# A change to a kernel

A Trainium2 kernel in raw Bass. Each change is traced through the code before it is run; then its result is given, and at the end why.

## The inputs

From the reference program:

~~~python
kernel_name = 'mk_seq_preln_d1_jaxref_r4_a006e2'
~~~

The reference program's inputs, by name, type and shape:

~~~text
L0_attn_x: float32 [2, 2048, 256]
L0_attn_wq: float32 [256, 256]
L0_attn_bq: float32 [256]
L0_attn_wk: float32 [256, 256]
L0_attn_bk: float32 [256]
L0_attn_wv: float32 [256, 256]
L0_attn_bv: float32 [256]
L0_attn_wo: float32 [256, 256]
L0_attn_bo: float32 [256]
L0_attn_w3d: float32 [3, 256]
L0_attn_b3d: float32 [3]
L0_ffn_gate_w: float32 [8, 256]
L0_ffn_gate_bias: float32 [8]
L0_ffn_w1: float32 [8, 256, 256]
L0_ffn_w3: float32 [8, 256, 256]
L0_ffn_w2: float32 [8, 256, 256]
L0_ffn_sw1: float32 [512, 256]
L0_ffn_sw3: float32 [512, 256]
L0_ffn_sw2: float32 [256, 512]
~~~

## The kernel

This version passes the check below. Parts that the changes do not touch are left out, as marked.

~~~python
import concourse.bass as bass
from concourse import mybir
from contextlib import ExitStack
P = 128
NB, S, D = 2, 2048, 256
NT = NB * S // P
TB = S // P
GT = 4
GB = TB // GT
KC = D // P
NX, TOPK = 8, 2
XW = D + NX
PW = 4 + NX
MW = XW + PW
VW = 2 * XW + 2
TRI = sum(S - P * k for k in range(TB))
KR = 32
NR = P
ONE_Q, ONE_K = 27, 29
NQ = 4
N_H, N_LH, N_LL, N_FQ, N_POS = 2, 4, 7, 14, 15
N_ACT, N_DVE = 10, 2
N_P = TB - GT + 2
N_LO = 4
NE = 8
NG = NT // GT
NS = 512
# ... lines 28 to 35 stand in the diff
H = 16
SCALE = 1.0 / (D // H) ** 0.5
EPS = 1e-5
f32 = mybir.dt.float32
f32r = mybir.dt.float32r
bf16 = mybir.dt.bfloat16
i32 = mybir.dt.int32
u32 = mybir.dt.uint32
ALU = mybir.AluOpType
ACT = mybir.ActivationFunctionType
AX = mybir.AxisListType
def wide_tile(T, i):
    return flat(T[:, bass.ds(i, 1), 0:XW])
def flat(ap):
    return ap.rearrange("p a n -> p (a n)")
def tile_of(T, i):
    return flat(T[:, bass.ds(i, 1), 0:D])
def attention_and_experts(nc, x, wv, bv, woT, bo, w3dT, b3d, gateT, gate_bias, wT, sw13T, sw2T, out):
    x_v = x.rearrange("b (t p) d -> p (b t) d", p=P)
    out_v = out.rearrange("b (t p) d -> p (b t) d", p=P)
    xs = nc.dram_tensor("slots_in", (NSLOT * P, RW), f32, kind="Internal").ap()
    ys = nc.dram_tensor("token_out", ((TOPK * NT + NSLOT) * P, D), f32, kind="Internal").ap()
    xs_p = xs.rearrange("(i p) d -> p i d", p=P)
    ys_p = ys.rearrange("(n p) d -> p n d", p=P)
    outer = ExitStack()
    X = outer.enter_context(nc.sbuf_tensor("X", [P, NT, XW], f32))
    st1 = outer.enter_context(nc.sbuf_tensor("st1", [P, NT, 6], f32))
    mv1 = outer.enter_context(nc.sbuf_tensor("mv1", [P, NT, 2], f32))
    ident = outer.enter_context(nc.sbuf_tensor("ident", [P, P], f32))
    eps_col = outer.enter_context(nc.sbuf_tensor("eps_col", [P, 1], f32))
    std1 = outer.enter_context(nc.sbuf_tensor("std1", [P, NT], f32))
    rstd1 = outer.enter_context(nc.sbuf_tensor("rstd1", [P, NT], f32))
    table = outer.enter_context(nc.sbuf_tensor("table", [P, 1], f32))
    before = outer.enter_context(nc.sbuf_tensor("before", [P, P], bf16))
# ... lines 70 to 73 left out
    tile_id = outer.enter_context(nc.sbuf_tensor("tile_id", [P, NSLOT], f32))
# ... lines 75 to 88 left out
    sw2_hi = outer.enter_context(nc.sbuf_tensor("sw2_hi", [P, MC, D], f32r))
    sw2_raw, sw2_lo = whole_and_low("sw2", [P, MC, D])
# ... lines 91 to 94 left out
    with ExitStack() as first:
        def of_choice(name, shape, dt=f32):
            return first.enter_context(nc.sbuf_tensor(name, shape, dt))
        of_choice("ahead_of_choice", [P, N_AT])
        logit = of_choice("logit", [P, NT, NX])
        score = of_choice("score", [P, NT, NX])
        pick = [of_choice(f"pick{k}", [P, NT, NX]) for k in range(TOPK)]
# ... lines 102 to 106 left out
    with ExitStack() as ctx:
        def sb(name, shape, dt=f32):
            return ctx.enter_context(nc.sbuf_tensor(name, shape, dt))
        def sem(name):
            return ctx.enter_context(nc.semaphore(name))
# ... lines 112 to 121 left out
        shift = sb("shift", [P, XW])
        w3_sq = sb("w3_sq", [P, KC, 3])
        reach = sb("reach", [P, 3])
# ... lines 125 to 127 left out
        no_row = sb("no_row", [P, NSLOT])
        one_zero = sb("one_zero", [P, TB, 2])
        st = sb("st", [P, TB, 6])
        mv = sb("mv", [P, TB, 2])
        std = sb("std", [P, TB])
        rstd = sb("rstd", [P, TB])
        VO = sb("VO", [P, TB, VW], f32r)
        pos = sb("pos", [P, TB, 3])
        pmax = sb("pmax", [P, 1])
        pbits = sb("pbits", [P, 1], i32)
        magic = sb("magic", [P, 1])
        hsum = sb("hsum", [P, TB, 3])
        l = sb("l", [P, TB, 3])
        terms = sb("terms", [P, TB, 9])
        t3 = sb("t3", [P, TB, 3])
        t3b = sb("t3b", [P, TB, 3])
        nrm = sb("nrm", [P, TB, 2])
        nrm2 = sb("nrm2", [P, TB, 2, 2])
        rden = sb("rden", [P, GT])
        with ExitStack() as first:
            def early(name, shape):
                return first.enter_context(nc.sbuf_tensor(name, shape, f32))
            wv_raw = early("wv_raw", [P, KC, D])
            woT_raw = early("woT_raw", [P, KC, D])
            FQ = early("FQ", [P, TB, P // KR, KR])
            FK = early("FK", [P, TB, P // KR, KR])
            wo_raw = early("wo_raw", [P, KC, D])
            bv_all = early("bv_all", [P, 2, KC, P])
            WoG = early("WoG", [P, KC, NX])
        E_hi = sb("E_hi", [P, NE, 512], f32r)
        E_lo = sb("E_lo", [P, NE, 512], f32r)
# ... lines 159 to 165 stand in the diff
        O_ps = (bank[4:8], bank[0:4])
        Q_ps = bank[0:4]
        N_ps = bank[4:8]
        s_x = [sem(f"s_x_group{g}") for g in range(GB)]
        s_zero = sem("s_zero")
        s_wv = sem("s_wv")
        s_wo = sem("s_wo")
        s_w3 = sem("s_w3")
        s_bcol = sem("s_bcol")
        s_b3 = sem("s_b3")
        s_bo = sem("s_bo")
        s_wst = sem("s_wst")
        s_wmv = sem("s_wmv")
        s_wot = sem("s_wot")
        s_wor = sem("s_wor")
        s_wog = sem("s_wog")
        s_wogr = sem("s_wogr")
        s_xg = sem("s_xg")
        s_st1 = sem("s_st1")
        s_mv1 = sem("s_mv1")
        s_xn0 = sem("s_xn0")
        s_t0 = sem("s_t0")
        s_h0 = sem("s_h0")
        s_lgc = sem("s_lgc")
        s_w = [sem(f"s_w{k}") for k in range(2)]
        s_shi = sem("s_shi")
        s_gate = sem("s_gate")
        s_std0 = sem("s_std0")
        s_rstd0 = sem("s_rstd0")
        s_re = sem("s_re")
        s_ex0 = sem("s_ex0")
# ... lines 197 to 202 left out
        s_cps = sem("s_cps")
# ... lines 204 to 214 left out
        s_xtl = sem("s_xtl")
# ... lines 216 to 222 left out
        s_c = sem("s_c")
        s_w3q = sem("s_w3q")
        s_rps = sem("s_rps")
        s_reach = sem("s_reach")
# ... lines 227 to 244 left out
        def shared_piece(w):
# ... lines 246 to 248 left out
            tiles = slice((w - n) * MC // 2, (w - n + 1) * MC // 2)
# ... lines 250 to 281 left out
        def _(sp):
# ... lines 283 to 291 left out
            for i in range(0, NSLOT, 9):
                w = min(9, NSLOT - i)
# ... lines 294 to 303 left out
        def _(pool):
# ... lines 305 to 312 left out
            pool.iota(no_row[:, :], pattern=[[P, NSLOT]], base=TOPK * NT * P, channel_multiplier=1,
# ... lines 314 to 318 left out
            for b in range(NB):
# ... lines 320 to 334 left out
                def add_shift(tiles):
                    for t in tiles:
                        pool.tensor_tensor(tile_of(X, b * TB + t), tile_of(X, b * TB + t), shift[:, 0:D], ALU.add)\
# ... lines 338 to 352 left out
                if b == 0:
                    pool.wait_ge(s_c, 1)
                    pool.wait_ge(s_bo, 16)
                    pool.tensor_tensor(shift[:, 0:D], shift[:, 0:D], bo_all[:, :], ALU.add).then_inc(s_shift, 1)
# ... lines 357 to 374 left out
                logits = X[:, b * TB:(b + 1) * TB, D:XW]
                pool.tensor_tensor(logits, logits, shift[:, D:XW].unsqueeze(1).to_broadcast([P, TB, NX]), ALU.add)\
# ... lines 377 to 383 left out
                if b == 0:
# ... lines 385 to 391 left out
                    pool.iota(tile_id[:, :], pattern=[[P, NSLOT]], base=0, channel_multiplier=0,
# ... lines 393 to 397 left out
        def _(act):
# ... lines 399 to 406 left out
            act.dma_start(bo_all[:, :], bo.rearrange("(a n) -> a n", a=1).to_broadcast([P, D])).then_inc(s_bo, 16)
            act.wait_ge(s_const, 11)
            act.activation(table[:, :], eps_col[:, :], ACT.Sqrt)
            for b in range(NB):
                def deviation(g0, n):
                    tiles = slice(g0 * GT, (g0 + n) * GT)
                    act.wait_ge(s_mv, TB * b + (g0 + n) * GT)
                    act.activation(std[:, tiles], mv[:, tiles, 1], ACT.Sqrt, bias=eps_col[:, 0:1]).then_inc(s_std, n)
                def group_hi(g):
                    for c in range(KC):
                        act.wait_ge(s_T, KC * (b * GB + g) + c + 1)
                        act.activation(XT_hi[:, g % 2, c, :], T_ps[g % 2][c][:, :], ACT.Copy).then_inc(s_xth, 1)
                def value_hi(g, j):
                    t = g * GT + j
                    act.wait_ge(s_vps[j % 2], 2 * (b * GB + g) + j // 2 + 1)
                    if g < GB - 1:
                        act.activation(X[:, b * TB + t, D:XW], V_ps[j][:, XW + 4:MW], ACT.Copy)
                    act.activation(VO[:, t, 0:XW], V_ps[j][:, 0:XW], ACT.Copy, scale=rstd[:, t:t + 1])\
                       .then_inc(s_voh, 1)
                group_hi(0)
                if b == 0:
                    deviation(0, 1)
                    group_hi(1)
                    for c in range(KC):
                        act.wait_ge(s_Mps, c + 1)
                        act.activation(M_hi[:, c, 0:XW], M_ps[c][:, 0:XW], ACT.Copy).then_inc(s_chi, 1)
                else:
                    deviation(0, GB)
                for g in range(GB):
                    if g + 1 < GB:
                        if b > 0 or g > 0:
# ... lines 438 to 452 stand in the diff
                                   ACT.Copy, scale=-2.0).then_inc(s_fka, 1)
                act.wait_ge(s_fz, 4 * (b + 1))
                act.wait_ge(s_f, N_POS * b + N_H)
                act.activation(FK[:, :, 0, 0:3], terms[:, :, 0:3], ACT.Copy, scale=-2.0).then_inc(s_fka, 1)
                act.activation(FQ[:, :, 0, 0:3], terms[:, :, 0:3], ACT.Copy).then_inc(s_fka, 1)
                key_terms(3, 2, 0)
                value_hi(GB - 1, 0)
                act.wait_ge(s_pos, N_P * b + N_P - 1)
                act.activation(X[:, b * TB + TB - GT:b * TB + TB, D:XW], P_ps[:, :, 4:PW], ACT.Copy).then_inc(s_xg, 1)
                act.wait_ge(s_f, N_POS * b + N_LH)
                key_terms(9, 3, 3)
                value_hi(GB - 1, 1)
                act.wait_ge(s_f, N_POS * b + N_LL)
                key_terms(18, 3, 6)
                value_hi(GB - 1, 2)
                value_hi(GB - 1, 3)
                act.wait_ge(s_part, 2)
                def turn_out(n):
                    kind, g = TURNS[n]
                    act.wait_ge(s_ft, len(TURNS) * b + n + 1)
                    if kind == "Q":
                        act.activation(QT[0:NR, columns(g)], F_ps[n % 4][0:NR, :], ACT.Copy).then_inc(s_fr, 1)
                    else:
                        act.activation(KTh[0:NR, columns(g)], F_ps[n % 4][0:NR, :], ACT.Copy,
                                       scale=part[0:NR, 0:1]).then_inc(s_fr, 1)
                        act.activation(KTl[0:NR, columns(g)], F_ps[n % 4][0:NR, :], ACT.Copy,
                                       scale=part[0:NR, 1:2]).then_inc(s_fr, 1)
                for n in range(N_FIRST):
                    if n not in BY_DVE:
                        turn_out(n)
                def high_part(n):
# ... lines 484 to 486 left out
                    act.activation(E_hi[:, n % NE, 0:w], blk, ACT.Copy).then_inc(s_eh_act, 1)
                def shared_hi(w):
                    raw, hi, _ = shared_piece(w)
                    act.wait_ge(s_w[w // (2 * KC)], 16)
                    act.activation(hi, raw, ACT.Copy).then_inc(s_shi, 1)
                rows = n = 0
                for half in halves:
                    for kt in range(GT * half[-1] + GT):
# ... lines 495 to 499 left out
                        act.activation(row, row, ACT.Sqrt).then_inc(s_dist, 1)
                    rows += GT * half[-1] + GT
                    if b + 1 == NB and rows == NROW:
                        act.wait_ge(s_mv1, TB)
                        act.activation(std1[:, 0:TB], mv1[:, 0:TB, 1], ACT.Sqrt, bias=eps_col[:, 0:1])\
                           .then_inc(s_std0, 1)
                    act.wait_ge(s_dist, b * NROW + rows)
                    for Q in half:
                        for kt in range(GT * Q + GT):
                            blk = block_of(Q, kt)[0]
                            act.activation(blk, blk, ACT.Exp, scale=-SCALE).then_inc(s_exp, 1)
# ... lines 511 to 522 left out
            act.activation(table[:, :], eps_col[:, :], ACT.Sqrt)
            for G in range(2):
                for c in range(KC):
                    act.wait_ge(s_t0, KC * G + c + 1)
                    act.activation(XT2_hi[:, G, c, :], N_ps[KC * G + c][:, :], ACT.Copy).then_inc(s_h0, 1)
        @block.vector
        def _(dve):
            dve.sem_inc(s_xtl, 2 * KC)
# ... lines 531 to 556 left out
            def group_lo(b, g):
                for c in range(KC):
                    dve.wait_ge(s_xth, KC * (b * GB + g) + c + 1)
                    dve.tensor_tensor(XT_lo[:, g % 2, c, :], T_ps[g % 2][c][:, :],
                                      XT_hi[:, g % 2, c, :].bitcast(f32), ALU.subtract).then_inc(s_xtl, 1)
            dve.wait_ge(s_const, 11)
            dve.tensor_copy(VO[:, :, XW:XW + 2], one_zero[:, :, :]).then_inc(s_M, 1)
# ... lines 564 to 581 left out
            dve.tensor_copy(M_hi[:, :, XW:MW], w3_raw[:, :, :]).then_inc(s_w3c, 1)
            dve.tensor_tensor(w3_sq[:, :, :], w3_raw[:, :, 0:3], w3_raw[:, :, 0:3], ALU.mult).then_inc(s_w3q, 1)
            dve.wait_ge(s_w3c, 2)
            dve.tensor_tensor(M_lo[:, :, XW:MW], w3_raw[:, :, :], M_hi[:, :, XW:MW].bitcast(f32), ALU.subtract)\
# ... lines 586 to 589 left out
            for c in range(KC):
                dve.wait_ge(s_chi, c + 1)
                dve.tensor_tensor(M_lo[:, c, 0:XW], M_ps[c][:, 0:XW], M_hi[:, c, 0:XW].bitcast(f32), ALU.subtract)\
                   .then_inc(s_M, 1)
            over_std(0, 0, 1)
            def scale_of_positions():
                dve.wait_ge(s_reach, 1)
                dve.wait_ge(s_b3, 16)
                dve.tensor_reduce(most[:, 0:1], reach[:, :], AX.X, ALU.max).then_inc(s_magic, 1)
# ... lines 599 to 601 left out
                dve.tensor_tensor(pmax[:, :], most[:, 0:1], most[:, 1:2], ALU.add).then_inc(s_magic, 1)
# ... lines 603 to 608 left out
            for b in range(NB):
                def value_lo(g, j):
                    t = g * GT + j
                    dve.wait_ge(s_voh, b * TB + t + 1)
                    dve.scalar_tensor_tensor(out=VO[:, t, XW + 2:VW], in0=V_ps[j][:, 0:XW], scalar=rstd[:, t:t + 1],
                                             in1=VO[:, t, 0:XW].bitcast(f32), op0=ALU.mult,
                                             op1=ALU.subtract).then_inc(s_vol, 1)
                for g in range(GB):
# ... lines 617 to 625 left out
                    for j in range(GT):
# ... lines 627 to 630 left out
                        dve.scalar_tensor_tensor(out=pos[:, t, :], in0=V_ps[j][:, XW:XW + 3], scalar=rstd[:, t:t + 1],
                                                 in1=b3_all[:, :], op0=ALU.mult, op1=ALU.add).then_inc(s_pos, 1)
# ... lines 633 to 646 left out
                dve.tensor_tensor(last, last, b3_all[:, :].unsqueeze(1).to_broadcast([P, GT, 3]), ALU.add)\
# ... lines 648 to 651 left out
                put(dve.tensor_scalar(hsum[:, :, :], pos[:, :, :], magic[:, 0:1], None, ALU.add))
# ... lines 653 to 662 left out
                put(dve.scalar_tensor_tensor(out=t3b[:, :, :], in0=h, scalar=2.0, in1=l[:, :, :],
                                             op0=ALU.mult, op1=ALU.add))
# ... lines 665 to 668 left out
                put(dve.tensor_reduce(nrm[:, :, 0], t3[:, :, :], AX.X, ALU.add))
# ... lines 670 to 672 left out
                put(dve.tensor_reduce(nrm[:, :, 1], t3b[:, :, :], AX.X, ALU.add))
# ... lines 674 to 708 left out
                def finish(Q, j):
# ... lines 710 to 715 left out
                    dve.reciprocal(rden[:, j:j + 1], O_ps[Q % 2][j][:, XW:XW + 1]).then_inc(s_rd, 1)
# ... lines 717 to 720 left out
                    dve.scalar_tensor_tensor(out=wide_tile(X, t), in0=O_ps[Q % 2][j][:, 0:XW], scalar=rden[:, j:j + 1],
                                             in1=wide_tile(X, t), op0=ALU.mult, op1=ALU.add).then_inc(s_x1, 1)
# ... lines 723 to 734 left out
                PK = [pick[k][:, 0:TB, :] for k in range(TOPK)]
# ... lines 736 to 741 left out
                def choice_of_batch0(n):
                    if n == 16:
# ... lines 744 to 747 left out
                        done(dve.tensor_tensor(L, X[:, 0:TB, D:XW], over_e(rstd1), ALU.mult))
# ... lines 749 to 751 left out
                    if n == 21:
# ... lines 753 to 755 left out
                        done(dve.tensor_reduce(red[:, 0:TB], TM, AX.X, ALU.add))
                        done(dve.reciprocal(red2[:, 0:TB], red[:, 0:TB]))
                    if n == 22:
                        done(dve.tensor_tensor(SC, TM, over_e(red2), ALU.mult))
                        done(dve.tensor_tensor(BI, SC, over_t(gbias), ALU.add))
# ... lines 761 to 764 left out
                    if n == 28:
                        done(dve.tensor_tensor(PK[0], over_t(rank), over_e(red2), ALU.is_equal))
                        done(dve.tensor_scalar(X[:, 0:TB, FIRST], red2[:, 0:TB], -1.0, float(NX), ALU.mult, ALU.add))
                        done(dve.scalar_tensor_tensor(out=BI, in0=PK[0], scalar=-3.0e38, in1=BI,
                                                      op0=ALU.mult, op1=ALU.add))
# ... lines 770 to 773 left out
                    if n == 31:
                        done(dve.tensor_tensor(PK[1], over_t(rank), over_e(red2), ALU.is_equal))
                        done(dve.tensor_tensor(CH, PK[0], PK[1], ALU.add))
                    if n == 32:
                        done(dve.tensor_tensor(TM, PK[1], SC, ALU.mult))
                        done(dve.tensor_reduce(X[:, 0:TB, W1], TM, AX.X, ALU.add))
                    if n == 33:
                        done(dve.tensor_tensor(TM, PK[0], SC, ALU.mult))
                        done(dve.tensor_reduce(X[:, 0:TB, DW], TM, AX.X, ALU.add))
# ... lines 783 to 828 left out
        def _(pe):
            pe.sem_inc(s_eb, NE)
            pe.wait_ge(s_const, 11)
            def group_transpose(b, g):
                G = b * GB + g
                pe.wait_ge(s_x[g], 16 * b + 16)
                for c in range(KC):
                    pe.wait_ge(s_xtl, KC * G + c + 1)
# ... lines 837 to 840 left out
            def positions(b):
                g = GB - 1
                G = b * GB + g
                pe.wait_ge(s_xtl, KC * G + 3 * KC)
                for j in range(GT):
                    tok = slice(j * P, (j + 1) * P)
                    for c in range(KC):
                        hi, lo = XT_hi[:, g % 2, c, tok], XT_lo[:, g % 2, c, tok]
                        pe.matmul(P_ps[:, j, :], hi, M_hi[:, c, XW:MW], start=(c == 0), stop=False)
                        pe.matmul(P_ps[:, j, :], hi, M_lo[:, c, XW:MW], start=False, stop=False)
                        mm = pe.matmul(P_ps[:, j, :], lo, M_hi[:, c, XW:MW], start=False, stop=(c == KC - 1))
                mm.then_inc(s_pps, 1)
            def values(b, g, tiles):
                G = b * GB + g
                pe.wait_ge(s_xtl, KC * G + 3 * KC)
                for j in tiles:
                    pe.wait_ge(s_vol, GT * G + j + 1)
                    tok = slice(j * P, (j + 1) * P)
                    w = MW if g < GB - 1 else XW
# ... lines 860 to 880 left out
            for c in range(KC):
                mm = pe.matmul(w3_ps, mean_of[:, :], w3_raw[:, c, :], start=(c == 0), stop=(c == KC - 1))
            mm.then_inc(s_w3m, 1)
            group_transpose(0, 1)
            value_weights(1)
            pe.wait_ge(s_wor, 1)
            pe.wait_ge(s_w3c, 1)
            for cd in range(KC):
                for cn in range(KC):
                    mm = pe.matmul(wog_ps[:, cd * NX:(cd + 1) * NX], wo_raw[:, cn, cd * P:(cd + 1) * P],
                                   w3_raw[:, cn, 4:PW], start=(cn == 0), stop=(cn == KC - 1))
            mm.then_inc(s_wog, 1)
            pe.wait_ge(s_wogr, 1)
            for ci in range(KC):
                for cd in range(KC):
                    mm = pe.matmul(M_ps[ci][:, D:XW], wv_raw[:, cd, ci * P:(ci + 1) * P], WoG[:, cd, :],
                                   start=(cd == 0), stop=(cd == KC - 1))
                mm.then_inc(s_Mps, 1)
            def constants():
                pe.wait_ge(s_bv, 2)
                for cd in range(KC):
                    pe.matmul(c_ps, bv_all[:, 0, cd, :], woT_raw[:, cd, :], start=(cd == 0), stop=(cd == KC - 1))
                for cd in range(KC):
                    pe.matmul(g_ps, bv_all[:, 0, cd, :], WoG[:, cd, :], start=(cd == 0), stop=False)
                for cn in range(KC):
                    mm = pe.matmul(g_ps, bv_all[:, 1, cn, :], w3_raw[:, cn, 4:PW], start=False, stop=(cn == KC - 1))
                mm.then_inc(s_cps, 1)
                pe.wait_ge(s_w3q, 1)
                for c in range(KC):
                    mm = pe.matmul(reach_ps, mean_of[:, :], w3_sq[:, c, :], start=(c == 0), stop=(c == KC - 1))
                mm.then_inc(s_rps, 1)
# ... lines 912 to 929 stand in the diff
                            pe.wait_ge(s_x1, b * TB + GT + j + 1)
                            values(b, 0, [j])
                    else:
                        if g + 1 < GB:
                            group_transpose(b, g + 1)
                        else:
                            positions(b)
                        values(b, g, range(GT))
                def copied(n):
                    pe.wait_ge(s_fr, N_ACT * b + copied_by_act(n))
                    pe.wait_ge(s_frd, N_DVE * b + copied_by_dve(n))
                def turn(n):
                    kind, g = TURNS[n]
                    pe.wait_ge(s_f, N_POS * b + (N_FQ if kind == "Q" else N_POS))
                    pe.wait_ge(s_fka, 5 * b + 5)
                    if n >= 4:
                        copied(n - 3)
                    F = FQ if kind == "Q" else FK
                    for j in range(GT):
                        mm = pe.transpose(F_ps[n % 4][0:NR, j * P:(j + 1) * P],
                                          F[:, g * GT + j, :, :].rearrange("p a n -> p (a n)"), ident[:, :])
                    mm.then_inc(s_ft, 1)
                for n in range(N_FIRST):
                    turn(n)
                first = len(halves[0])
                need = {(0, 0): 2, (1, 0): 3, (1, GT): 4, (2, 0): 6, (2, 2 * GT): 7, (3, 3 * GT): 8}
                for n, (Q, kt) in enumerate(sq_blocks):
                    if n < NQ:
                        pe.wait_ge(s_vol, GT + TB * b + TB - GT + n + 1)
                    if (Q, kt) in need:
                        copied(need[Q, kt])
# ... lines 961 to 968 left out
                for n, (Q, kt) in enumerate(blocks):
# ... lines 970 to 985 left out
                    for qt in range(q0, GT * Q + GT):
                        j = qt - GT * Q
                        if kt == 0:
                            pe.wait_ge(s_x1, b * TB + GT * Q + j + 1)
                        cols = slice((qt - q0) * P, (qt - q0 + 1) * P)
                        pe.matmul(O_ps[Q % 2][j][:, 0:XW + 2], E_hi[:, n % NE, cols], VO[:, kt, 0:XW + 2],
                                  start=(kt == 0), stop=False)
                        pe.matmul(O_ps[Q % 2][j][:, 0:XW], E_hi[:, n % NE, cols], VO[:, kt, XW + 2:VW],
                                  start=False, stop=False)
                        mm = pe.matmul(O_ps[Q % 2][j][:, 0:XW + 2], E_lo[:, n % NE, cols], VO[:, kt, 0:XW + 2],
                                       start=False, stop=(kt == qt))
                        if kt == qt and j < GT - 1:
                            mm.then_inc(s_acc, 1)
                    mm.then_inc(s_eb, 1)
    with ExitStack() as ctx:
        def sb(name, shape, dt=f32):
            return ctx.enter_context(nc.sbuf_tensor(name, shape, dt))
        def sem(name):
            return ctx.enter_context(nc.semaphore(name))
        mv, std, rstd = mv1, std1, rstd1
        XT_hi, XT_lo = XT2_hi, XT2_lo
        with ExitStack() as first:
            first.enter_context(nc.sbuf_tensor("rows_turned", [P, 3, 2 * KC * GT * P], f32))
            sg = first.enter_context(nc.sbuf_tensor("sg", [P, 2, GT * P], f32))
            h_hi = first.enter_context(nc.sbuf_tensor("h_hi", [P, 2, GT * P], f32r))
            with nc.sbuf_tensor("hf", [P, 2, GT * P], f32) as hf:
                pass
            h_lo = first.enter_context(nc.sbuf_tensor("h_lo", [P, 2, GT * P], f32r))
        XS = sb("XS", [P, 4, RW])
        XSN = sb("XSN", [P, 2, D])
        sr = sb("sr", [P, 2, D])
        hr = sb("hr", [P, 2, D])
        hT_hi = sb("hT_hi", [P, 2, KC, P], f32r)
# ... lines 1019 to 1037 stand in the diff
        n_f = sb("n_f", [P, NX])
        ends = sb("ends", [P, NX])
        base = sb("base", [P, NX])
        which = sb("which", [P, NSLOT])
        expert = sb("expert", [P, NSLOT], i32)
        with nc.sbuf_tensor("W_hi", [P, KC, NX, 3 * D], f32r) as W_hi:
            with nc.sbuf_tensor("W_raw", [P, KC, NX, 3 * D], f32) as W_raw:
                pass
            with nc.sbuf_tensor("W_lo", [P, KC, NX, 3 * D], f32r) as W_lo:
# ... lines 1047 to 1052 stand in the diff
        XT_ps, S_ps, HT_ps, Y_ps = bank[0:2], bank[2:4], bank[4:6], bank[6:8]
        s_home = sem("f_home")
        s_std = sem("f_std")
        s_rstd = sem("f_rstd")
        s_xn = sem("f_xn")
        s_T = sem("f_T")
        s_xth = sem("f_xth")
        s_xtl = sem("f_xtl")
        s_g = sem("f_g")
        s_u = sem("f_u")
        s_sg = sem("f_sg")
        s_hf = sem("f_hf")
        s_hh = sem("f_hh")
        s_hl = sem("f_hl")
# ... lines 1067 to 1072 stand in the diff
        s_slot = sem("f_slot")
        s_sc = [sem(f"f_sc{g}") for g in range(NG)]
        s_cols = sem("f_cols")
        s_sel = sem("f_sel")
        s_sn = sem("f_sn")
        s_wr = sem("f_wr")
        s_wrh = sem("f_wrh")
        s_wrl = sem("f_wrl")
        s_xs = [sem(f"f_xs{i}") for i in range(4)]
        s_xsT = sem("f_xsT")
        s_xsh = sem("f_xsh")
        s_xsl = sem("f_xsl")
        s_s1 = sem("f_s1")
        s_sr = sem("f_sr")
        s_hr = sem("f_hr")
        s_hT = sem("f_hT")
        s_hTh = sem("f_hTh")
        s_hTl = sem("f_hTl")
        s_s2 = sem("f_s2")
        s_ys = sem("f_ys")
        s_yst = [sem(f"f_yst{i}") for i in range(NYS)]
        s_yg = [sem(f"f_yg{g}") for g in range(NG)]
        s_meta = sem("f_meta")
        s_mt = sem("f_mt")
        s_y = sem("f_y")
        s_yy = sem("f_yy")
        s_out = sem("f_out")
        N_XTL = KC
        N_TURNED = 2
        N_EARLY = 4
        HALF = 6
        def place(G):
            return G % 2 if G < HALF else (G - HALF) % 2
        def group_to_add(n):
            return {2: [0], 3: [1], 4: [2], 5: [3, 4], 6: [5], 7: [6]}.get(n - MC * HALF, [])
        def pairs_to_add(n):
            return {1: [0], 2: [1], 3: [2], 4: [3, 4], 5: [5], 6: [6], 7: [7]}.get(n - MC * HALF, [])
        def rows_back(v):
            return 16 * len(range(v, NSLOT, NYS))
        block = ctx.enter_context(nc.Block())
        @block.sync
        def _(sp):
# ... lines 1115 to 1118 left out
            for g in range(NG):
                sp.wait_ge(s_sc[g], 16 * TOPK * GT)
            for k in range(4):
                sp.dma_start(XS[:, k, :], xs_p[:, k, :]).then_inc(s_xs[k], 16)
            for i in range(4, NSLOT):
# ... lines 1124 to 1128 left out
            for g in range(NG):
                for k in range(TOPK):
# ... lines 1131 to 1138 left out
        def _(pool):
# ... lines 1140 to 1144 left out
            def scatter(t, k):
                pool.indirect_dma_start(out=xs,
                                        out_offset=bass.IndirectOffsetOnAxis(ap=slot[k][:, t:t + 1], axis=0),
                                        in_=X[:, t, 0:RW], in_offset=None).then_inc(s_sc[t // GT], 16)
# ... lines 1149 to 1155 left out
            for t in range(GT, NT):
                if t % GT == 0 and t >= 2 * GT:
                    pool.wait_ge(s_sc[t // GT - 2], 16 * TOPK * GT)
                for k in range(TOPK):
                    scatter(t, k)
            def meta_of(i):
# ... lines 1162 to 1164 left out
                pool.tensor_tensor(home[:, i:i + 1], back[:, i:i + 1], row[:, HOME:HOME + 1], ALU.add).then_inc(s_meta, 1)
                pool.tensor_tensor(by_weight[:, i:i + 1], is_first[:, i:i + 1], row[:, DW:DW + 1], ALU.mult)\
                    .then_inc(s_meta, 1)
                pool.wait_ge(s_meta, 2 * i + 2)
                pool.tensor_copy(to_row[:, i:i + 1], home[:, i:i + 1]).then_inc(s_mt, 1)
                pool.tensor_tensor(by_weight[:, i:i + 1], by_weight[:, i:i + 1], row[:, W1:W1 + 1], ALU.add)\
# ... lines 1171 to 1174 left out
            for i in range(NSLOT):
                if i + 3 < NSLOT:
# ... lines 1177 to 1182 left out
        def _(act):
            act.sem_inc(s_ys, 2)
            act.sem_inc(s_xth, N_TURNED * KC)
            act.activation(std[:, TB:NT], mv[:, TB:NT, 1], ACT.Sqrt, bias=eps_col[:, 0:1]).then_inc(s_std, 1)
            act.activation(table[:, :], eps_col[:, :], ACT.Exp)
            def group_hi(G):
                for c in range(KC):
                    act.wait_ge(s_T, KC * G + c + 1)
                    act.activation(XT_hi[:, place(G), c, :], T_ps[c][:, :], ACT.Copy).then_inc(s_xth, 1)
# ... lines 1192 to 1196 left out
            def chunk_hi(n):
# ... lines 1198 to 1200 left out
                act.activation(h_hi[:, n % 2, :], hf[:, n % 2, :], ACT.Copy).then_inc(s_hh, 1)
            def shared(groups):
                for G in groups:
                    for n in range(MC * G, MC * G + MC):
                        gate_silu(n)
                        chunk_hi(n)
                        if n % MC == 2 and G + 1 in groups and G + 1 >= N_TURNED:
                            group_hi(G + 1)
                        w = n - MC
                        if w == 0:
                            act.wait_ge(s_wr, 16 * NX)
                        if 0 <= w < KC * NX:
                            act.activation(W_hi[:, w % KC, w // KC, :], W_raw[:, w % KC, w // KC, :],
                                           ACT.Copy).then_inc(s_wrh, 1)
# ... lines 1215 to 1217 left out
            def hidden_hi(i, v):
                act.wait_ge(s_hT, i + 1)
                act.activation(hT_hi[:, v, :, :], HT_ps[v][:, 0:D].rearrange("p (c n) -> p c n", c=KC), ACT.Copy)\
# ... lines 1221 to 1224 left out
            def tokens_hi(i, v):
                act.wait_ge(s_xsT, i + 1)
                act.activation(XST_hi[:, v, :, :], XT_ps[v][:, 0:D].rearrange("p (c n) -> p c n", c=KC), ACT.Copy)\
                   .then_inc(s_xsh, 1)
            def output(i, v):
# ... lines 1230 to 1233 left out
                act.activation(YS[:, i % NYS, :], Y_ps[v][:, 0:D], ACT.Copy, scale=by_weight[:, i:i + 1])\
                   .then_inc(s_ys, 1)
            for i in range(-3, NSLOT):
                if i + 3 < NSLOT:
                    tokens_hi(i + 3, (i + 3) % 2)
                if 0 <= i + 2 < NSLOT:
                    silu(i + 2, i % 2)
                if 0 <= i + 1 < NSLOT:
# ... lines 1242 to 1249 left out
        def _(dve):
            dve.sem_inc(s_xtl, N_XTL + N_TURNED * KC)
# ... lines 1252 to 1261 left out
            def group_lo(G):
                for c in range(KC):
                    dve.wait_ge(s_xth, KC * G + c + 1)
                    dve.tensor_tensor(XT_lo[:, place(G), c, :], T_ps[c][:, :], XT_hi[:, place(G), c, :].bitcast(f32),
                                      ALU.subtract).then_inc(s_xtl, 1)
# ... lines 1267 to 1286 left out
            PK = [pick[k][:, TB:NT, :] for k in range(TOPK)]
# ... lines 1288 to 1291 left out
            done(dve.tensor_tensor(L, X[:, TB:NT, D:XW], over_e(rstd), ALU.mult))
# ... lines 1293 to 1295 left out
            done(dve.tensor_reduce(r1, TM, AX.X, ALU.add))
            done(dve.reciprocal(r2, r1))
            done(dve.tensor_tensor(SC, TM, over_e(red2), ALU.mult))
            done(dve.tensor_tensor(BI, SC, over_t(gbias), ALU.add))
            for k in range(TOPK):
# ... lines 1301 to 1309 left out
                if k + 1 < TOPK:
                    hidden_low(0)
                    dve.tensor_scalar(X[:, TB:NT, FIRST], r2, -1.0, float(NX), ALU.mult, ALU.add).then_inc(s_cols, 1)
                    dve.wait_ge(s_cols, 1)
                    done(dve.scalar_tensor_tensor(out=BI, in0=PK[k], scalar=-3.0e38, in1=BI,
                                                  op0=ALU.mult, op1=ALU.add))
                    hidden_whole(1)
            done(dve.tensor_tensor(CH, PK[0], PK[1], ALU.add))
            assert step[0] == N_CHOSEN
            for k, out in ((1, X[:, TB:NT, W1]), (0, X[:, TB:NT, DW])):
                done(dve.tensor_tensor(TM, PK[k], SC, ALU.mult))
                done(dve.tensor_reduce(out, TM, AX.X, ALU.add))
            done(dve.tensor_tensor(X[:, TB:NT, DW], X[:, TB:NT, DW], X[:, TB:NT, W1], ALU.subtract))
            hidden_whole(2)
            dve.wait_ge(s_cnt, 1)
            done(dve.tensor_copy(total[:, :, :], C_ps[1].rearrange("p (t e) -> p e t", t=NT)))
            flat3 = [ap[:, :, :].rearrange("p e t -> p (e t)") for ap in (keep, total, upto)]
            done(dve.tensor_tensor_scan(out=flat3[2], data0=flat3[0], data1=flat3[1], initial=0.0,
                                        op0=ALU.mult, op1=ALU.add))
            done(dve.tensor_scalar(n_i[:, :], upto[:, :, NT - 1], float(P - 1), None, ALU.add))
            done(dve.tensor_scalar(n_j[:, :], n_i[:, :], 0x7FFFFFFF - (P - 1), None, ALU.bitwise_and))
            done(dve.tensor_copy(n_f[:, :], n_j[:, :]))
            hidden_low(2)
            done(dve.tensor_tensor_scan(out=ends[:, :], data0=one8[:, :], data1=n_f[:, :], initial=0.0,
                                        op0=ALU.mult, op1=ALU.add))
            done(dve.tensor_tensor(base[:, :], ends[:, :], n_f[:, :], ALU.subtract))
            done(dve.tensor_tensor(upto[:, :, :], upto[:, :, :],
                                   base[:, :].unsqueeze(2).to_broadcast([P, NX, NT]), ALU.add))
            done(dve.tensor_tensor(slot_e[:, :, :], C_ps[0].rearrange("p (t e) -> p t e", t=NT),
                                   upto[:, :, :].rearrange("p e t -> p t e"), ALU.add))
            for k in range(TOPK):
                done(dve.tensor_tensor(tmp[:, :, :], pick[k][:, :, :], slot_e[:, :, :], ALU.mult))
                done(dve.tensor_reduce(red[:, :], tmp[:, :, :], AX.X, ALU.add))
                dve.tensor_copy(slot[k][:, :], red[:, :]).then_inc(s_slot, 1)
                if k == 0:
                    hidden_whole(3)
            hidden_low(3)
            def slot_experts():
                done(dve.tensor_tensor(passed[:, :, :], tile_id[:, :].unsqueeze(2).to_broadcast([P, NSLOT, NX]),
                                       ends[:, :].unsqueeze(1).to_broadcast([P, NSLOT, NX]), ALU.is_ge))
                done(dve.tensor_reduce(which[:, :], passed[:, :, :], AX.X, ALU.add))
                done(dve.tensor_scalar(expert[:, :], which[:, :], float(NX - 1), None, ALU.min))
# ... lines 1352 to 1357 stand in the diff
                    dve.tensor_tensor(X[:, tiles, 0:D], X[:, tiles, 0:D], YG[:, tiles, 0, :], ALU.add)\
                       .then_inc(s_y, 2)
            def add_pairs(g):
                dve.wait_ge(s_yg[g], 16 * TOPK)
                for h in range(0, GT, 2):
                    tiles = slice(g * GT + h, g * GT + h + 2)
                    dve.tensor_tensor(YG[:, tiles, 0, :], YG[:, tiles, 0, :], YG[:, tiles, 1, :], ALU.add)\
                       .then_inc(s_yy, 1)
            def add_shared(G, z):
                if z == 0:
# ... lines 1368 to 1381 stand in the diff
                            for g in group_to_add(n):
                                add_routed(g)
                            for g in pairs_to_add(n):
                                add_pairs(g)
                        if n >= N_EARLY:
                            hidden_low(n)
                        w = n - MC
                        if 0 <= w < KC * NX:
                            dve.wait_ge(s_wrh, w + 1)
                            dve.tensor_tensor(W_lo[:, w % KC, w // KC, :], W_raw[:, w % KC, w // KC, :],
                                              W_hi[:, w % KC, w // KC, :].bitcast(f32), ALU.subtract)\
                               .then_inc(s_wrl, 1)
                        if n % MC == 0 and G - 1 in groups:
                            add_shared(G - 1, 0)
                            add_shared(G - 1, 1)
                        if n % MC == 1 and G + 1 in groups and G + 1 >= N_TURNED:
                            group_xn(G + 1)
                        if n % MC == 2 and G + 1 in groups and G + 1 >= N_TURNED:
                            group_lo(G + 1)
                add_shared(groups[-1], 0)
                add_shared(groups[-1], 1)
            shared(range(HALF))
            def hidden_lo(i, v):
                dve.wait_ge(s_hTh, i + 1)
                dve.tensor_tensor(hT_lo[:, v, :, :], HT_ps[v][:, 0:D].rearrange("p (c n) -> p c n", c=KC),
                                  hT_hi[:, v, :, :].bitcast(f32), ALU.subtract).then_inc(s_hTl, 1)
            def hidden(i, v):
                dve.wait_ge(s_sr, i + 1)
                dve.tensor_tensor(hr[:, v, :], S_ps[v][:, D:2 * D], sr[:, v, :], ALU.mult).then_inc(s_hr, 1)
            def slot_rows(i):
                dve.wait_ge(s_xs[i % 4], 16 * (i // 4) + 16)
# ... lines 1413 to 1417 left out
                dve.tensor_scalar(is_first[:, i:i + 1], row[:, FIRST:FIRST + 1], which[:, i:i + 1], None,
                                  ALU.is_equal).then_inc(s_sel, 1)
                dve.tensor_scalar(back[:, i:i + 1], row[:, FIRST:FIRST + 1], which[:, i:i + 1], -float(P * NT),
# ... lines 1421 to 1426 left out
            for i in range(-3, NSLOT):
                if i + 4 < NSLOT:
                    slot_rows(i + 4)
                if i + 3 < NSLOT:
                    tokens_lo(i + 3, (i + 3) % 2)
                if 0 <= i + 2 < NSLOT:
                    hidden(i + 2, i % 2)
                if 0 <= i + 1 < NSLOT:
                    hidden_lo(i + 1, (i + 1) % 2)
            dve.wait_ge(s_xsT, NSLOT)
            dve.wait_ge(s_mt, 2 * NSLOT)
# ... lines 1438 to 1444 left out
        def _(pe):
# ... lines 1446 to 1449 left out
            def group_transpose(G):
                pe.wait_ge(s_xn, GT * G + GT)
                for c in range(KC):
                    pe.wait_ge(s_xtl, N_XTL + KC * (G - 1) + c + 1)
# ... lines 1454 to 1457 left out
            def products(n):
                G, m = n // MC, n % MC
                pe.wait_ge(s_xtl, N_XTL + KC * G + KC)
# ... lines 1461 to 1468 left out
            def outputs(n):
                G, m = n // MC, n % MC
                pe.wait_ge(s_hl, n + 1)
                for j in range(GT):
                    if m == 0 and j % 2 == 0 and G > 0:
                        pe.wait_ge(s_zf, 2 * (G - 1) + j // 2 + 1)
                    tok = slice(j * P, (j + 1) * P)
                    mm = three(Z_ps[j // 2][:, (j % 2) * D:(j % 2 + 1) * D], h_hi[:, n % 2, tok],
                               h_lo[:, n % 2, tok], sw2_hi[:, m, :], sw2_lo[:, m, :],
                               m == 0 and j % 2 == 0, m == MC - 1, skip_group_check=True)
                    if m == MC - 1 and j == 1:
                        mm.then_inc(s_z, 1)
                mm.then_inc(s_hu, 1)
            def shared(groups, ahead):
                for G in groups:
                    for n in range(MC * G, MC * G + MC):
# ... lines 1485 to 1488 left out
                        if n > MC * groups[0]:
                            outputs(n - 1)
                        if n % MC == 2 and G + 1 in groups and G + 1 >= N_TURNED:
# ... lines 1492 to 1494 left out
                outputs(MC * groups[-1] + MC - 1)
# ... lines 1496 to 1506 left out
            pe.wait_ge(s_zf, 2 * HALF)
# ... lines 1508 to 1541 left out
            for i in range(-3, NSLOT):
                v = i % 2
                if i + 3 < NSLOT:
                    load_expert(i + 3, (i + 3) % 4)
                    transpose_tokens(i + 3, 1 - v, (i + 3) % 4, (i + 3) // 4)
                if 0 <= i + 2 < NSLOT:
                    gate_up(i + 2, v, (i + 2) % 4)
                if 0 <= i + 1 < NSLOT:
# ... lines 1550 to 1553 left out
            pe.wait_ge(s_ys, NSLOT + 2)
            shared(range(HALF, NG), ())
    outer.close()
def kernel(**inputs):
# ... lines 1558 to 1572 left out
    for name, v in laid.items():
        arrays[f"in_{name}_dram"] = v = _np.ascontiguousarray(v)
        args.append(nc.dram_tensor(f"in_{name}_dram", v.shape, _mybir.dt.from_np(v.dtype), kind="ExternalInput").ap())
    args.append(nc.dram_tensor("out_0_dram", (NB, S, D), f32, kind="ExternalOutput").ap())
# ... lines 1577 to 1579 left out
~~~

## The check

Each version is built for the chip and then run in the instruction-level simulator with its race detector on. The run must end, and the outputs must be finite and agree with the reference within bounds. A version can fail by a data race, a semaphore race, a deadlock, NaN or inf, wrong values, a read of memory that it has not written, or a refusal by the build. The simulator fills memory that was never written with NaN and refuses most reads of bytes that still belong to an earlier tile.

## Change 1, to the kernel above

~~~diff
--- before.py
+++ after.py
@@ -28,8 +28,8 @@
 MC = NS // P
 NSLOT = NT * TOPK + NX - 1
 N_CHOSEN = 19
+N_ASIDE = 2
 N_AT = TRI + KC * PW + P + KC * 8
-N_CHOICE = 6 * NT * NX + NT * NX // 2 + 2 * NT
 RW = D + 6
 MEAN, RSTD, FIRST, HOME, W1, DW = range(D, RW)
 NYS = 4
@@ -159,7 +159,7 @@
         bank = [ctx.enter_context(nc.psum_tensor(f"a_bank{i}", [P, 512], f32)) for i in range(8)]
         T_ps, V_ps = (bank[4:6], bank[6:8]), bank[0:4]
         M_ps = bank[0:2]
-        c_ps, g_ps, reach_ps = bank[4][:, 0:D], bank[4][:, D:XW], bank[4][:, XW:XW + 3]
+        c_ps, g_ps, reach_ps = bank[6][:, 0:D], bank[6][:, D:XW], bank[6][:, XW:XW + 3]
         wo_ps, w3_ps, wog_ps = bank[2], bank[3][:, 0:PW], bank[3][:, 16:16 + KC * NX]
         P_ps = bank[4][:, 0:GT * PW].rearrange("p (t c) -> p t c", t=GT)
         F_ps = bank[4:8]
@@ -438,15 +438,15 @@
                             group_hi(g + 1)
                         if b == 0:
                             deviation(g + 1, 1)
+                    if b == 0 and g == 1:
+                        act.wait_ge(s_cps, 1)
+                        act.wait_ge(s_rps, 1)
+                        act.activation(shift[:, :], bank[6][:, 0:XW], ACT.Copy).then_inc(s_c, 1)
+                        act.activation(reach[:, :], reach_ps, ACT.Sqrt, scale=float(D * D)).then_inc(s_reach, 1)
                     act.wait_ge(s_rstd, b * GB + g + 1)
                     if g < GB - 1:
                         for j in range(GT):
                             value_hi(g, j)
-                    if b == 0 and g == 0:
-                        act.wait_ge(s_cps, 1)
-                        act.wait_ge(s_rps, 1)
-                        act.activation(shift[:, :], bank[4][:, 0:XW], ACT.Copy).then_inc(s_c, 1)
-                        act.activation(reach[:, :], reach_ps, ACT.Sqrt, scale=float(D * D)).then_inc(s_reach, 1)
                 def key_terms(at, n, src):
                     act.activation(FK[:, :, 1, at:at + 3 * n].rearrange("p t (a c) -> p t a c", a=n),
                                    terms[:, :, src:src + 3].unsqueeze(2).to_broadcast([P, TB, n, 3]),
@@ -912,18 +912,19 @@
             for b in range(NB):
                 for g in range(GB):
                     if b == 0:
-                        if g == 1:
+                        if g == 2:
                             pe.wait_ge(s_c, 1)
                             pe.wait_ge(s_reach, 1)
                         if 1 < g + 1 < GB:
                             group_transpose(0, g + 1)
+                        if g == 1:
+                            pe.wait_ge(s_xtl, 4 * KC)
+                            constants()
                         if g == 0:
                             pe.wait_ge(s_M, 4)
                         if g == GB - 1:
                             positions(0)
                         values(0, g, range(GT))
-                        if g == 0:
-                            constants()
                     elif g == 0:
                         group_transpose(b, 1)
                         for j in range(GT):
@@ -1019,19 +1020,19 @@
         hT_lo = sb("hT_lo", [P, 2, KC, P], f32r)
         XST_hi = sb("XST_hi", [P, 2, KC, P], f32r)
         XST_lo = sb("XST_lo", [P, 2, KC, P], f32r)
-        sb("rest", [P, 3 * 512 - 4 * 6])
+        is_first = sb("is_first", [P, NSLOT])
+        back = sb("back", [P, NSLOT])
+        home = sb("home", [P, NSLOT])
+        by_weight = sb("by_weight", [P, NSLOT])
+        sb("rest", [P, 3 * 512 - 4 * 6 - 4 * (NSLOT + 1)])
         YS = sb("YS", [P, NYS, D])
-        sb("rest2", [P, N_AT - 16384])
-        sb("choice", [P, N_CHOICE])
+        sb("rest2", [P, 2 * 2 * GT * P])
+        ZT = [sb("ZT0", [P, GT, D])]
         slot_e = sb("slot_e", [P, NT, NX])
         total = sb("total", [P, NX, NT])
         upto = sb("upto", [P, NX, NT])
         passed = sb("passed", [P, NSLOT, NX])
-        is_first = sb("is_first", [P, NSLOT])
-        back = sb("back", [P, NSLOT])
-        home = sb("home", [P, NSLOT])
         to_row = sb("to_row", [P, NSLOT], u32)
-        by_weight = sb("by_weight", [P, NSLOT])
         slot = [sb(f"slot{k}", [P, NT], u32) for k in range(TOPK)]
         n_i = sb("n_i", [P, NX], i32)
         n_j = sb("n_j", [P, NX], i32)
@@ -1047,6 +1048,7 @@
                 pass
         YG = sb("YG", [P, NT, TOPK, D])
         sb("W_rest", [P, 2 * KC * NX * 3 * D - NT * TOPK * D])
+        ZT.append(sb("ZT1", [P, GT, D]))
         bank = [ctx.enter_context(nc.psum_tensor(f"bank{i}", [P, 512], f32)) for i in range(8)]
         C_ps = (bank[1][:, 0:NT * NX], bank[1][:, NT * NX:2 * NT * NX])
         T_ps, G_ps, U_ps, Z_ps = bank[0:2], bank[2:4], bank[4:6], bank[6:8]
@@ -1067,6 +1069,7 @@
         s_hu = sem("f_hu")
         s_z = sem("f_z")
         s_zf = sem("f_zf")
+        s_za = sem("f_za")
         s_r = sem("f_r")
         s_ex = sem("f_ex")
         s_cnt = sem("f_cnt")
@@ -1352,6 +1355,8 @@
                 dve.sem_inc(s_slot, 1)
             def add_routed(g):
                 dve.wait_ge(s_zf, 2 * g + 2)
+                if g < N_ASIDE:
+                    dve.wait_ge(s_za, 2 * g + 2)
                 for h in range(0, GT, 2):
                     tiles = slice(g * GT + h, g * GT + h + 2)
                     dve.wait_ge(s_yy, g * 2 + h // 2 + 1)
@@ -1368,14 +1373,26 @@
                     dve.wait_ge(s_z, G + 1)
                 else:
                     dve.wait_ge(s_hu, MC * G + MC)
+                if G < N_ASIDE:
+                    dve.tensor_copy(ZT[G][:, 2 * z:2 * z + 2, :], Z_ps[z][:, :].rearrange("p (t n) -> p t n", t=2))\
+                       .then_inc(s_zf, 1)
+                    return
                 dve.wait_ge(s_sc[G], 16 * TOPK * GT)
                 xz = X[:, G * GT + 2 * z:G * GT + 2 * z + 2, 0:D]
                 dve.tensor_tensor(xz, xz, Z_ps[z][:, :].rearrange("p (t n) -> p t n", t=2), ALU.add).then_inc(s_zf, 1)
+            def add_aside(G):
+                dve.wait_ge(s_zf, 2 * G + 2)
+                dve.wait_ge(s_sc[G], 16 * TOPK * GT)
+                for z in range(2):
+                    xz = X[:, G * GT + 2 * z:G * GT + 2 * z + 2, 0:D]
+                    dve.tensor_tensor(xz, xz, ZT[G][:, 2 * z:2 * z + 2, :], ALU.add).then_inc(s_za, 1)
             def shared(groups):
                 for G in groups:
                     for n in range(MC * G, MC * G + MC):
                         if n >= N_EARLY:
                             hidden_whole(n)
+                        if MC * 5 <= n < MC * 5 + N_ASIDE:
+                            add_aside(n - MC * 5)
                         if n == MC:
                             slot_experts()
                         if G >= HALF:
~~~

### Trace

1. The hunks in order.
 - Constants: `N_ASIDE = 2` is added and `N_CHOICE` removed.
 - `c_ps, g_ps, reach_ps` move from bank 4 to bank 6, columns 0:256, 256:264 and 264:267.
 - ScalarE: the read of `s_cps`/`s_rps` and the writes of `shift`/`reach` move from the end of g=0 to g=1, after `group_hi(2)` and `deviation(2, 1)`.
 - PE: `constants()` moves from after `values(0,0)` to g=1, after `group_transpose(0,2)` and a wait `s_xtl >= 4*KC`. The waits on `s_c` and `s_reach` move to g=2.
 - Second phase, SBUF: `is_first`, `back`, `home`, `by_weight` move into `rest`; `rest2` shrinks or grows; `choice` goes; `ZT0` and `ZT1` are new.
 - New semaphore `f_za`. `add_routed` waits on it. `add_shared` copies into `ZT` for G<2. `add_aside` runs at n=20 and 21.

2. Bank 6 before `constants()`. `T_ps = (bank[4:6], bank[6:8])`, so group 1 is transposed into banks 6 and 7. Can ScalarE or VectorE still read them when PE overwrites bank 6? `dve.sem_inc(s_xtl, 2 * KC)` gives 4; groups 0 and 1 add 2 each, so 8 = `4*KC` means both subtractions of group 1 are complete. Each waited for its `s_xth`, so ScalarE's reads are complete too.

3. Bank 6 after `constants()`. The next writer is `group_transpose(0, 3)` at g=2. PE first waits `s_c >= 1` and `s_reach >= 1`, both incremented by the ScalarE reads themselves. At g=1 the transpose is of group 2, into banks 4 and 5, and waits `s_xtl >= KC*2+c+1` = 5, 6, which covers group 0's readers bank by bank. During the ScalarE read, PE writes only `V_ps`, banks 0 to 3. No bank is shared there.

4. Flags in bank 6. `c_ps`, `g_ps` and `reach_ps` each open with start after the previous group has ended, and a start clears bits but not data, as the Trainium skill's PSUM page says. `shift` reads `bank[6][:, 0:XW]`, matching the new names. `reach_ps` gets `s_rps`. Values are kept.

5. Is there a cycle through ScalarE in phase 1? At g=1 ScalarE does `group_hi(2)` (needs PE's transpose, issued before `constants()`), then `deviation(2,1)` (needs `s_mv >= 12`), then waits `s_cps`. PE's `constants()` needs `s_bv`, `s_w3q` and `s_xtl` 8, and none of them needs ScalarE's g=1 work. `values(0,1)` needs `s_vol` from group 0, whose `value_hi` calls ran at ScalarE's g=0. PE and ScalarE close without a loop.

6. VectorE waits on `s_reach` in `scale_of_positions`; its call site is left out. A cycle would need that call to precede the group 2 statistics or group 1's `group_lo`. That is an open risk and no printed line shows it. Pool's `pool.wait_ge(s_c, 1)` delays `shift`, the additions that follow and all else behind it on Pool; the lines before it are left out too.

7. Lifetimes of the operands read later. `bv_all`, `woT_raw`, `WoG` share bytes with `E_hi`/`E_lo`. E is written after `turn_out`, whose `s_ft` comes from PE transposes issued after `constants()`. PE matmuls complete in program order, so these reads are over.

8. Second-phase layout, in floats from the start of the context. `XS` is 4*262 = 1048, and seven tensors of 512 bring it to 4632. Four vectors of 71 take 72 each if padded to 32 bytes: 288. `rest` = 1536-24-288 = 1224. The end is 6144, as before, which is the size of `rows_turned`. `YS` fills 6144 to 7168, exactly over `sg`. `rest2` = 2048 covers `h_hi` and `h_lo` to 9216. `ZT0` is 9216 to 10240. So `ZT0` does not touch `sg`, `h_hi`, `hf` or `h_lo`, all of which are live while it is.

9. What else lies at `ZT0`? The choice tensors sit at N_AT = 17408+24+128+16 = 17576, above it. First-phase tensors are dead. `slot_e` now starts at 10240, and `W_hi` near 11896, earlier by about 130 floats. `W_hi` spans 17576 in both versions. ScalarE writes it only after `chunk_hi(4)`, which depends on VectorE's hidden work for n=4, placed behind the whole choice sequence. `W_raw` starts near 24184, above 19304.

10. Is the `rows_turned` area live when the moved vectors are written? VectorE writes `is_first` and `back` in `slot_rows`, printed calls after `shared(range(HALF))`. That ends with `add_shared(5, 1)` waiting `s_hu`, so PE's group 5 work is over. `home` and `by_weight` follow on Pool. The earliest `slot_rows` call is left out.

11. Can late groups 6 and 7 overwrite the moved vectors? VectorE waits `s_xsT >= NSLOT` and `s_mt >= 2 * NSLOT`, so Pool has finished with `is_first`, `back` and `home`. `by_weight` is read by ScalarE in `output(i, v)` up to i=70. PE's `wait_ge(s_ys, NSLOT + 2)` before `shared(range(HALF, NG), ())` orders products, and VectorE writes `XT_lo` only after ScalarE's `s_xth`, which comes behind `output` in ScalarE's FIFO queue. The exact addresses of the row and turned tensors are left out. `to_row`, which feeds the row DMAs, stays outside this area.

12. Space. `ZT1` adds 4096 bytes and the lower part shrinks by about 528, net about 3.5 KB. The context ends near 37496 floats, 149984 bytes. The printed outer tensors (X 33792, small ones 2112, `tile_id` 288) and shared weights of about 24576 give 60768, in all about 210752. Usable is about 212992. Hidden small tensors fill part of the 2.2 KB, so the total cannot be closed. The squeezing of the vectors into `rest` is consistent with a fit, not proof. This is the build risk.

13. `add_shared` for G=0, 1. `dve.tensor_copy(ZT[G][:, 2*z:2*z+2, :], Z_ps[z]...)` reads fp32 PSUM `[P,2,256]` and writes fp32 SBUF of the same shape, one PSUM input: legal. It increments `s_zf` by 1, so PE's waits `2*(G-1)+j//2+1` keep their counts (1, 2, then 3, 4).

14. `add_aside`. MC=4, so the test `20 <= n < 22` is met in G=5 of the first call only. G=0 waits `s_zf >= 2`, G=1 `s_zf >= 4`; by n=20 VectorE has already issued groups 0 to 3. `s_sc[G] >= 16*2*4` orders the scatter's read of X before the addition, and Pool does not depend on it. `s_za` ends at 4.

15. `add_routed(g)` for g=0, 1 runs in n ≥ 26 of the second call and waits `s_za >= 2, 4`, so the X read-modify-write is ordered on VectorE. The output rows depend on `s_y`, whose increments stay. No other printed reader takes `s_zf` as "X is ready". The sum order for X is X + Z then + YG, as before.

16. `N_CHOICE` has no other printed use; hidden lines may only be assumed free of it. One extra semaphore is taken of the 256 on the core, of which some are reserved.

17. Weighing: the printed lines carry no certain fault. The riskiest new access is the reuse of bank 6 by `constants()`, closed by `pe.wait_ge(s_xtl, 4 * KC)` before and the waits on `s_c`/`s_reach` at g=2 after. The remaining doubts are the hidden `scale_of_positions` call, the SBUF total and `by_weight` near the end. The forecast is a pass.

Verdict before the run: it passes the check (chance of passing: 79 in 100).

### Result

The version passed the check. It also gave the right result on a Trainium2 chip.

## Why change 1 passed

A near version read memory that it had not written, or went out of bounds:

~~~text
RuntimeError: Attempt to read data for sbuf tensor sg (id: 90) accessed memory that's potentially conflicting with
  - ZT (line 1004, 
~~~

From that version to this one:

~~~diff
--- before.py
+++ after.py
@@ -31,5 +31,4 @@
 N_ASIDE = 2
 N_AT = TRI + KC * PW + P + KC * 8
-N_CHOICE = 6 * NT * NX + NT * NX // 2 + 2 * NT
 RW = D + 6
 MEAN, RSTD, FIRST, HOME, W1, DW = range(D, RW)
@@ -1022,17 +1021,17 @@
         XST_hi = sb("XST_hi", [P, 2, KC, P], f32r)
         XST_lo = sb("XST_lo", [P, 2, KC, P], f32r)
+        is_first = sb("is_first", [P, NSLOT])
+        back = sb("back", [P, NSLOT])
+        home = sb("home", [P, NSLOT])
+        by_weight = sb("by_weight", [P, NSLOT])
+        sb("rest", [P, 3 * 512 - 4 * 6 - 4 * (NSLOT + 1)])
         YS = sb("YS", [P, NYS, D])
-        ZT = sb("ZT", [P, N_ASIDE, GT, D])
-        sb("rest", [P, N_AT - 14872 - N_ASIDE * GT * D])
-        sb("choice", [P, N_CHOICE])
+        sb("rest2", [P, 2 * 2 * GT * P])
+        ZT = [sb("ZT0", [P, GT, D])]
         slot_e = sb("slot_e", [P, NT, NX])
         total = sb("total", [P, NX, NT])
         upto = sb("upto", [P, NX, NT])
         passed = sb("passed", [P, NSLOT, NX])
-        is_first = sb("is_first", [P, NSLOT])
-        back = sb("back", [P, NSLOT])
-        home = sb("home", [P, NSLOT])
         to_row = sb("to_row", [P, NSLOT], u32)
-        by_weight = sb("by_weight", [P, NSLOT])
         slot = [sb(f"slot{k}", [P, NT], u32) for k in range(TOPK)]
         n_i = sb("n_i", [P, NX], i32)
@@ -1050,4 +1049,5 @@
         YG = sb("YG", [P, NT, TOPK, D])
         sb("W_rest", [P, 2 * KC * NX * 3 * D - NT * TOPK * D])
+        ZT.append(sb("ZT1", [P, GT, D]))
         bank = [ctx.enter_context(nc.psum_tensor(f"bank{i}", [P, 512], f32)) for i in range(8)]
         C_ps = (bank[1][:, 0:NT * NX], bank[1][:, NT * NX:2 * NT * NX])
@@ -1375,5 +1375,5 @@
                     dve.wait_ge(s_hu, MC * G + MC)
                 if G < N_ASIDE:
-                    dve.tensor_copy(ZT[:, G, 2 * z:2 * z + 2, :], Z_ps[z][:, :].rearrange("p (t n) -> p t n", t=2))\
+                    dve.tensor_copy(ZT[G][:, 2 * z:2 * z + 2, :], Z_ps[z][:, :].rearrange("p (t n) -> p t n", t=2))\
                        .then_inc(s_zf, 1)
                     return
@@ -1386,5 +1386,5 @@
                 for z in range(2):
                     xz = X[:, G * GT + 2 * z:G * GT + 2 * z + 2, 0:D]
-                    dve.tensor_tensor(xz, xz, ZT[:, G, 2 * z:2 * z + 2, :], ALU.add).then_inc(s_za, 1)
+                    dve.tensor_tensor(xz, xz, ZT[G][:, 2 * z:2 * z + 2, :], ALU.add).then_inc(s_za, 1)
             def shared(groups):
                 for G in groups:
~~~

Live ranges decide this, a rule from the code and the message. `add_shared` for groups 0 and 1 writes `ZT` from n=4 and n=8 on, and `add_aside` reads it at n=20 and 21, while `sg`, `h_hi` and `h_lo` still serve every hidden chunk. `ZT` therefore must not share their bytes.

Counted in floats from the start of the second context, `rows_turned` is 0 to 6144, `sg` 6144 to 7168, and `h_hi` and `h_lo` 7168 to 9216. In this version the tensors up to `rest` end at 6144 and `YS` covers 6144 to 7168; its ScalarE writes come after `shared(range(HALF))`. `sb("rest2", [P, 2 * 2 * GT * P])` adds 2048, so `ZT0` is 9216 to 10240. `ZT1` follows `W_rest`, at 36472 to 37496, past the expert weights.

The near version put `YS` straight after `XST_lo`, at 4632 to 5656, and `ZT` at 5656 to 7704. That covers all of `sg` and 536 floats of `h_hi`. Its message names exactly this pair: a read of `sg` conflicting with `ZT`. Placing `rest` before `YS` and `rest2` after it moves `ZT0` past `h_lo`, and `ZT1` lies past the expert weights, so the overlap is gone.

In the first phase, bank 6 is kept safe by `pe.wait_ge(s_xtl, 4 * KC)` before `constants()` and by the waits on `s_c` and `s_reach` at g=2.

The trace in hindsight. The forecast was right. Step 8 decided it: `ZT0` at 9216 to 10240 clears `sg`, `h_hi`, `hf` and `h_lo`, and the near version's message shows that this was the live risk. Step 17 ranked the bank 6 reuse as riskiest and left `ZT0` out of the closing ranking.

The run settles three doubts: the SBUF total of step 12 fits, the `scale_of_positions` call of step 6 makes no cycle, and the moved vectors of steps 10 and 11 are not overwritten while still needed. Steps 6, 10, 11, 12 and 16 rested partly on left-out lines.

To carry over. When a new SBUF buffer is placed by padding over tensors of an earlier overlay, compute its start and end and compare them with every overlaid tensor still used between its first write and last read. Here that meant `sg`, `h_hi`, `hf` and `h_lo`, and the turned tensors under `rows_turned`.
